# A change to a kernel

A Trainium2 kernel in Tile. Each change is traced through the code before it is run; then its result is given, and at the end why.

## The inputs

From the reference program:

~~~python
kernel_name = 'mk_conv_preact_d2_conv_nchw96_69f851'
~~~

The reference program's inputs, by name, type and shape:

~~~text
x: float32 [32, 96, 56, 56]
L0_conv_w1: float32 [576, 96, 1, 1]
L0_conv_b1: float32 [576]
L0_conv_g1: float32 [576]
L0_conv_be1: float32 [576]
L0_conv_m1: float32 [576]
L0_conv_v1: float32 [576]
L0_conv_w2: float32 [576, 1, 3, 3]
L0_conv_b2: float32 [576]
L0_conv_g2: float32 [576]
L0_conv_be2: float32 [576]
L0_conv_m2: float32 [576]
L0_conv_v2: float32 [576]
L0_conv_w3: float32 [96, 576, 1, 1]
L0_conv_b3: float32 [96]
L0_conv_g3: float32 [96]
L0_conv_be3: float32 [96]
L0_conv_m3: float32 [96]
L0_conv_v3: float32 [96]
L1_conv_conv0_w: float32 [32, 32, 3, 3]
L1_conv_conv0_b: float32 [32]
L1_conv_conv05_w: float32 [64, 64, 1, 1]
L1_conv_conv05_b: float32 [64]
L1_conv_conv1_w: float32 [64, 64, 1, 1]
L1_conv_conv1_b: float32 [64]
L1_conv_conv2_w: float32 [96, 96, 3, 3]
L1_conv_conv2_b: float32 [96]
L1_conv_alpha_w1: float32 [8, 32]
L1_conv_alpha_b1: float32 [8]
L1_conv_alpha_w2: float32 [1, 8]
L1_conv_alpha_b2: float32 [1]
L1_conv_gfreq_w1: float32 [8, 32]
L1_conv_gfreq_b1: float32 [8]
L1_conv_gfreq_w2: float32 [128, 8]
L1_conv_gfreq_b2: float32 [128]
L1_conv_gsp_w1: float32 [8, 32]
L1_conv_gsp_b1: float32 [8]
L1_conv_gsp_w2: float32 [64, 8]
L1_conv_gsp_b2: float32 [64]
L1_conv_gfft_w1: float32 [8, 32]
L1_conv_gfft_b1: float32 [8]
L1_conv_gfft_w2: float32 [128, 8]
L1_conv_gfft_b2: float32 [128]
~~~

## The kernel

This version passes the check below. Parts that the changes do not touch are left out, as marked.

~~~python
import math
from contextlib import ExitStack
import concourse.bass as bass
import concourse.tile as tile
from concourse import bass_isa, mybir
from concourse._compat import with_exitstack
from concourse.masks import make_identity
F32 = mybir.dt.float32
F32R = mybir.dt.float32r
BF16 = mybir.dt.bfloat16
FP8 = mybir.dt.float8e4
U8 = mybir.dt.uint8
U32 = mybir.dt.uint32
AF = mybir.ActivationFunctionType
ALU = mybir.AluOpType
AX = mybir.AxisListType
PSUM = bass.MemoryType.PSUM
C, H, W = 96, 56, 56
HW = H * W
HID = 576
NB = 5
NQ = HID // 32
HH, HN = H // 2, 14 * W // 2
PQ = 30
QS = (HH + 1) * PQ + 2
NCH = 7
CR = H // NCH
CN = CR * W
G = 32
L = 57
MAGIC = 1.5 * 2.0**23
TWO_PI = 6.283185
BN_EPS = 1e-5
SLACK = 0.3
GO_F, GO_T, GO_S, NGO = 0, 64, 128, 160
GI_FR, GI_FI, GI_S, GI_TR, GI_TI = 160, 288, 416, 544, 672
NG = 800
def blk(b):
    return 128 if b < NB - 1 else HID - 128 * (NB - 1)
def view(ap, offset, dims):
    return bass.AP(ap.tensor, ap.offset + offset, [list(ap.ap[0])] + [list(d) for d in dims])
class Step:
    def __init__(self, run, key=None, after=(), psum=None, until=None, **work):
        self.run, self.key, self.after, self.work = run, key, dict(after), work
        self.psum, self.until = psum, until
def arrange(streams, loose, buffers, lead, B):
    free = {"pe": 0.0}
    done = {}
# ... lines 49 to 53 left out
    def ready(x):
        return max([done[k] + lag for k, lag in x.after.items()], default=0.0)
    def stages(x):
        t = ready(x)
        if x.psum:
            t = max(t, held[x.psum][0])
        for eng, w in x.work.items():
            t = max(t, free.get(eng, 0.0))
            yield eng, t, t + w
            t += w
    def settle(x):
        lacking = [k for k in x.after if k not in done]
        if lacking:
            asleep.setdefault(lacking[0], []).append(x)
        else:
            awake.append(x)
    def issue(x):
        end = ready(x)
        for eng, t, end in list(stages(x)):
            free[eng] = end
            if x.psum and eng == x.until:
                held[x.psum] = held[x.psum][1:] + [end]
        x.run()
        if x.key is not None:
            done[x.key] = end
            for y in asleep.pop(x.key, []):
                settle(y)
# ... lines 81 to 95 left out
        _, _, n = min(options)
# ... lines 97 to 101 left out
def block_kernel(ctx: ExitStack, tc: tile.TileContext, out: bass.AP, a: dict):
    nc = tc.nc
    x_in = a["x"]
    B = x_in.shape[0]
    cp = ctx.enter_context(tc.tile_pool(name="const", bufs=1))
    xp = ctx.enter_context(tc.tile_pool(name="xp", bufs=3))
    p2 = ctx.enter_context(tc.tile_pool(name="p2", bufs=2))
    ps0 = ctx.enter_context(tc.tile_pool(name="ps0", bufs=2, space=PSUM))
    ps1 = ctx.enter_context(tc.tile_pool(name="ps1", bufs=4, space=PSUM))
    dp = ctx.enter_context(tc.tile_pool(name="dram", bufs=2, space=bass.MemoryType.DRAM))
    def bank(pool, name):
        return pool.tile([128, 512], F32, tag="bank", name=name)
    def pair(name):
        return ps0.tile([128, 2, 512], F32, tag="pair", name=name)
    xts = {}
    def load(i):
        xt = xp.tile([C, HW], F32, tag="x", name=f"x{i}")
        src = x_in[i].rearrange("c h w -> c (h w)")
        for at in range(0, HW, 2 * HN):
            nc.sync.dma_start(out=xt[:, at : at + 2 * HN], in_=src[:, at : at + 2 * HN])
        xts[i] = xt
    load(0)
    def const(name, eng=nc.scalar):
        src = a[name]
        t = cp.tile(list(src.shape), F32, tag=name, name=name)
        eng.dma_start(out=t, in_=src)
        return t
    gmat = const("gmat")
    with tc.tile_pool(name="prep", bufs=1) as pp:
        def load_tmp(name):
            src = a[name]
            t = pp.tile(list(src.shape), F32, tag=name, name=name)
            nc.scalar.dma_start(out=t, in_=src)
            return t
        def quantise(w, p, name, dst=None):
            nc.scalar.activation(w, w, AF.Tanh)
            mx = pp.tile([p, 1], F32, tag=f"mx{name}", name=f"mx{name}")
            nc.vector.tensor_reduce(mx, w, AX.X, ALU.max, apply_absolute_value=True)
            am = pp.tile([p, 1], F32, tag=f"am{name}", name=f"am{name}")
            nc.gpsimd.partition_all_reduce(am, mx, p, bass_isa.ReduceOp.max)
            rc = pp.tile([p, 1], F32, tag=f"rc{name}", name=f"rc{name}")
            nc.vector.tensor_scalar(am, am, 2.0, None, ALU.mult)
            nc.vector.reciprocal(rc, am)
            nc.vector.tensor_scalar(w, w, rc, 0.5, ALU.mult, ALU.add)
            nc.vector.tensor_scalar(w, w, 15.0, MAGIC, ALU.mult, ALU.add)
            nc.vector.tensor_scalar(w, w, MAGIC, 2.0, ALU.subtract, ALU.mult)
            nc.vector.tensor_scalar(w, w, 15.0, None, ALU.subtract)
            if dst is not None:
                nc.vector.tensor_copy(dst, w, saturate=False)
        w1 = cp.tile([C, 128 * NB], F32R, tag="w1r", name="w1r")
        nc.vector.memset(w1[:, HID:].bitcast(F32), 0.0)
        quantise(load_tmp("w1"), C, "1", w1[:, :HID])
        w2 = load_tmp("w2")
        quantise(w2, 128, "2")
        nc.vector.tensor_tensor(w2, w2, load_tmp("mask2"), ALU.mult)
        w3 = cp.tile([128, NB * C], FP8, tag="w3q", name="w3q")
        quantise(load_tmp("w3"), 128, "3", w3)
        eye = load_tmp("eye16")
        dw = []
        for g in range(NQ):
            d = cp.tile([128, 4, 64], FP8, tag=f"dw{g}", name=f"dw{g}")
            nc.vector.tensor_tensor(
                view(d.rearrange("p s m -> p (s m)"), 0, [[64, 4], [4, 16], [1, 4]]),
                view(w2, 16 * g, [[4, 4], [0, 16], [1, 4]]),
                view(eye, 0, [[0, 4], [1, 16], [0, 4]]),
                ALU.mult,
                saturate=False,
            )
            dw.append(d)
        v5 = load_tmp("vec576")
        v4 = load_tmp("vec32")
        v3 = load_tmp("vec96")
        def batchnorm(v, p, at, n, name):
            col = lambda k: v[:, at + k * n : at + (k + 1) * n]
            s = cp.tile([p, n], F32, tag=f"s{name}", name=f"s{name}")
            o = cp.tile([p, n], F32, tag=f"o{name}", name=f"o{name}")
            nc.vector.tensor_scalar(s, col(4), BN_EPS, None, ALU.add)
            nc.scalar.activation(s, s, AF.Sqrt)
            nc.vector.reciprocal(s, s)
            nc.vector.tensor_tensor(s, s, col(1), ALU.mult)
            nc.vector.tensor_tensor(o, col(0), col(3), ALU.subtract)
            nc.vector.tensor_tensor(o, o, s, ALU.mult)
            nc.vector.tensor_tensor(o, o, col(2), ALU.add)
            return s, o
        A1, B1 = batchnorm(v5, 128, 0, NB, "1")
        nc.vector.tensor_scalar(A1, A1, 16.0, None, ALU.mult)
        nc.vector.tensor_scalar(B1, B1, 16.0 * 15.0, 7.5, ALU.mult, ALU.add)
        A2, B2 = batchnorm(v4, 128, 0, NQ, "2")
# ... lines 190 to 193 left out
        def signed(name, factor):
            w = const(name)
            f = load_tmp(factor)
            nc.vector.tensor_tensor(w, w, f, ALU.mult)
            return w
        raw = load_tmp("wc")
        wc = cp.tile([C, 6, 3 * C], F32, tag="wcw", name="wcw")
        tap = lambda k: raw[:, 3 * C * k : 3 * C * (k + 1)]
        sm = pp.tile([C, 3 * C], F32, tag="wsum", name="wsum")
        nc.vector.tensor_scalar(wc[:, 0, :], tap(0), 1.0 / 4, None, ALU.mult)
        nc.gpsimd.tensor_copy(wc[:, 5, :], tap(2))
        nc.vector.tensor_tensor(sm, tap(0), tap(2), ALU.add)
        for k, op in ((1, ALU.add), (2, ALU.subtract)):
            nc.vector.tensor_tensor(wc[:, k, :], sm, tap(1), op)
            nc.vector.tensor_scalar(wc[:, k, :], wc[:, k, :], -1.0 / 6, None, ALU.mult)
# ... lines 209 to 213 left out
        bias1 = signed("bias1", "bcoef1")
        cw2 = signed("cw2", "coef2")
    p1 = ctx.enter_context(tc.tile_pool(name="p1", bufs=1))
    p3 = ctx.enter_context(tc.tile_pool(name="p3", bufs=3))
    ident32 = const("ident32")
    e2t, e2 = const("e2t"), const("e2")
    ee = const("ee")
# ... lines 221 to 227 left out
    mhalf = cp.tile([C, 1], F32, tag="mhalf", name="mhalf")
    nc.vector.memset(mhalf, -0.5)
    hids = []
    for k in range(2):
        t = cp.tile([128, 128], F32, tag=f"hid{k}", name=f"hid{k}")
        nc.gpsimd.memset(t, 0.0)
        nc.gpsimd.memset(t[G : G + 1], 1.0)
        hids.append(t)
    q1s = []
    for k in range(2):
        t = cp.tile([128, 4, QS], FP8, tag=f"q1s{k}", name=f"q1s{k}")
# ... lines 239 to 241 left out
    for b in range(NB):
        t = cp.tile([128, 4, 2 * HN], FP8, tag=f"q2_{b}", name=f"q2_{b}")
# ... lines 244 to 246 left out
    s0 = cp.tile([128, QS], F32, tag="s0", name="s0")
    nc.gpsimd.memset(s0, 0.0)
    cat = cp.tile([C, H + 2, W + 2], F32, tag="cat", name="cat")
    nc.gpsimd.memset(cat, 0.0)
    def group_stats(s, stats, name):
        def first():
            mv = p2.tile([C, 2], F32, tag="mv", name=f"mv{name}")
            st = p2.tile([C, 4], F32, tag="st", name=f"st{name}")
            mean, rstd, gap, d = (st[:, k : k + 1] for k in range(4))
            s["mean"], s["rstd"], s["gap"], s["dev"] = mean, rstd, gap, d
            nc.vector.bn_aggr(mv, stats().rearrange("p c s -> p (c s)"))
            pm = bank(ps1, f"pm{name}")
            nc.tensor.matmul(pm[:C, 0:1], gmat, mv[:, 0:1], start=True, stop=True)
            nc.vector.tensor_copy(mean, pm[:C, 0:1])
            nc.vector.tensor_tensor(d, mv[:, 0:1], mean, ALU.subtract)
            s["t"] = p2.tile([C, 1], F32, tag="gt", name=f"gt{name}")
            nc.vector.scalar_tensor_tensor(s["t"], d, d, mv[:, 1:2], ALU.mult, ALU.add)
        def second():
            pv = bank(ps1, f"pv{name}")
            nc.tensor.matmul(pv[:C, 0:1], gmat, s["t"], start=True, stop=True)
            ve = p2.tile([C, 1], F32, tag="ve", name=f"ve{name}")
            nc.vector.tensor_scalar(ve, pv[:C, 0:1], 1e-5, None, ALU.add)
            nc.gpsimd.tensor_tensor(s["rstd"], ve, mhalf, ALU.pow)
            nc.vector.tensor_tensor(s["gap"], s["dev"], s["rstd"], ALU.mult)
        return first, second
    def quant_act(ps, scale, offset, dst, whole):
        nc.scalar.activation(dst, ps, AF.Relu, bias=offset, scale=scale)
        w = whole.bitcast(U32)
        nc.vector.tensor_scalar(w, w, 4, 0x0F0F0F0F, ALU.logical_shift_right, ALU.bitwise_and)
    stats2 = {}
    loose = []
    def layer0(i):
        s = {"d": {}}
        def parity(u, half=None):
            if half is None:
                return view(xts[i], W * (u // 2) + u % 2, [[2 * W, HH], [2, HH]])
            return view(xts[i], W * (u // 2) + u % 2 + 2 * W * 14 * half, [[2 * W, 14], [2, HH]])
        first, second = group_stats(s, lambda: s["bn"], f"a{i}")
        def count(j):
            if j == 0:
                s["bn"] = p2.tile([C, NCH, 6], F32, tag="bn", name=f"bn{i}")
            nc.vector.bn_stats(s["bn"][:, j, :], xts[i][:, j * CN : (j + 1) * CN])
        def norm():
            mean, rstd = s["mean"], s["rstd"]
            stats2[i] = p2.tile([C, 8, 6], F32, tag="bn2", name=f"bn2{i}")
            ab = p2.tile([C, 2], F32, tag="ab", name=f"ab{i}")
            nc.vector.tensor_scalar(ab[:, 0:1], rstd, 1.0, None, ALU.add)
            nc.vector.tensor_scalar(ab[:, 1:2], mean, rstd, None, ALU.mult)
            nc.vector.tensor_tensor(ab[:, 1:2], B3, ab[:, 1:2], ALU.subtract)
            s["ab"] = ab
            s["hi"] = p1.tile([C, 4, 2 * HN], F32R, tag="hi", name=f"hi{i}")
            s["lo"] = p1.tile([C, 4, 2 * HN], F32R, tag="lo", name=f"lo{i}")
        def split(u):
            v = p1.tile([C, 2 * HN], F32, tag="v", name=f"v{i}_{u}")
            nc.vector.tensor_scalar(
                v.rearrange("p (h w) -> p h w", w=HH), parity(u), s["mean"], s["rstd"], ALU.subtract, ALU.mult
            )
            nc.scalar.copy(s["hi"][:, u, :], v)
            nc.gpsimd.tensor_tensor(s["lo"][:, u, :], v, s["hi"][:, u, :].bitcast(F32), ALU.subtract)
            if u == 3:
                nc.gpsimd.tensor_scalar(xts[i], xts[i], s["ab"][:, 0:1], s["ab"][:, 1:2], ALU.mult, ALU.add)
        def expand(b, u):
            k = blk(b)
            ps = pair(f"pe{i}_{b}_{u}")
            for half in range(2):
                for n, part in enumerate((s["hi"], s["lo"])):
                    nc.tensor.matmul(
                        ps[:, half, :HN],
                        w1[:, 128 * b : 128 * (b + 1)],
                        part[:, u, HN * half : HN * (half + 1)],
                        start=(n == 0),
                        stop=(n == 1),
                    )
            q = q1s[(NB * i + b) % 2]
            q = q[:k, u, :]
            dst = view(q.bitcast(U8), PQ * (u // 2) + u % 2, [[14 * PQ, 2], [PQ, 14], [1, HH]])
            src = ps[:k, :, :HN].rearrange("p a (h w) -> p a h w", w=HH)
            quant_act(src, A1[:k, b : b + 1], B1[:k, b : b + 1], dst, q)
        def leave(b, u):
            n = blk(b) // 32
            if u == 0:
                s["sd", b] = dp.tile([4, 16, 2 * n, QS], FP8, tag=f"sd{n}", name=f"sd{i}_{b}")
            q = q1s[(NB * i + b) % 2]
            nc.sync.dma_start(out=s["sd", b][u], in_=q[: blk(b), u, :])
        def enter(b, h):
            d = p3.tile([128, 4, QS], FP8, tag="d", name=f"d{i}_{b}_{h}")
            n = 4 * QS - 4
            src = s["sd", b][:, :, 4 * h : 4 * (h + 1), :].rearrange("u c g n -> (u c) (g n)")[:, :n]
            src = bass.AP(src.tensor, src.offset, [list(src.ap[0]), [1, 2], [1, n]])
            nc.sync.dma_start(out=d.rearrange("p g n -> p (g n)")[:, :n], in_=src)
            for g in range(2):
                s["d"][b, 2 * h + g] = d[:, 2 * g : 2 * g + 2, :]
        def depthwise(b, g):
            n = 4 * b + g
            ps = pair(f"pd{i}_{n}")
            for half in range(2):
                for y in range(2):
                    for t in range(2):
                        nc.tensor.matmul(
                            ps[64 * t : 64 * (t + 1), half, :HN],
                            dw[n][:, 2 * t + y, :],
                            view(s["d"][b, g][:, t, :], PQ * (14 * half + y), [[PQ, 14], [1, HH]]),
                            start=(y == 0),
                            stop=(y == 1),
                        )
            q = p3.tile([128, 2 * HN], FP8, tag="q2s", name=f"q2s{i}_{n}")
            quant_act(ps[:, :, :HN], A2[:, n : n + 1], B2[:, n : n + 1], q.bitcast(U8).rearrange("p (a n) -> p a n", n=HN), q)
            s["q", b, g] = q
        def leave2(b, g):
            n = blk(b) // 32
            if g == 0:
                s["gd", b] = dp.tile([n, 32, 4, 2 * HN], FP8, tag=f"gd{n}", name=f"gd{i}_{b}")
            nc.sync.dma_start(out=s["gd", b][g], in_=s["q", b, g])
        def enter2(b):
            nc.sync.dma_start(out=q2[b][: blk(b)], in_=s["gd", b].rearrange("g c u n -> (g c) u n"))
        def project(u):
            ps = pair(f"pp{i}_{u}")
            for half in range(2):
                for b in range(NB):
                    nc.tensor.matmul(
                        ps[:C, half, :HN],
                        w3[:, b * C : (b + 1) * C],
                        q2[b][:, u, HN * half : HN * (half + 1)],
                        start=(b == 0),
                        stop=(b == NB - 1),
                    )
            for half in range(2):
                part = parity(u, half)
                src = ps[:C, half, :HN].rearrange("p (h w) -> p h w", w=HH)
                nc.vector.scalar_tensor_tensor(part, src, A3, part, ALU.mult, ALU.add)
        def stats(j):
            nc.vector.bn_stats(stats2[i][:, j, :], xts[i][:, j * 392 : (j + 1) * 392])
        groups_of = lambda b: range(blk(b) // 32)
        K = lambda *k: (i,) + k
# ... lines 381 to 396 left out
        deep = [
            [
# ... lines 399 to 407 left out
                )
                for g in groups_of(b)
            ]
            for b in range(NB)
        ]
        tail = [
            Step(lambda u=u: project(u), after={K("in2", NB - 1): 2.6}, psum="pair", until="dve", pe=1.75, dve=1.25) for u in range(4)
        ]
        tail += [Step(lambda j=j: stats(j), K("stats", j), dve=0.55) for j in range(8)]
        q = list(body[0])
        for b in range(1, NB):
            q += body[b] + deep[b - 1]
        for b in range(NB):
            loose.extend([Step(lambda b=b, u=u: leave(b, u), K("out", b, u), {K("e", b, u): 0.0}, sp=0.6) for u in range(4)])
            for h in range(blk(b) // 64):
                loose.append(Step(lambda b=b, h=h: enter(b, h), K("in", b, h), {K("out", b, 3): 2.3}, sp=0.6))
            for g in groups_of(b):
                loose.append(Step(lambda b=b, g=g: leave2(b, g), K("out2", b, g), {K("w", b, g): 0.0}, sp=0.6))
            last = K("out2", b, blk(b) // 32 - 1)
            loose.append(Step(lambda b=b: enter2(b), K("in2", b), {last: 2.3}, sp=0.6))
        return head, q + deep[NB - 1] + tail
    def layer1(i):
        s = {}
        first, second = group_stats(s, lambda: stats2[i], f"b{i}")
        def norm():
            mean, rstd = s["mean"], s["rstd"]
            s["F"] = p1.tile([G * 3 + 2, HW], F32, tag="F", name=f"F{i}")
            nc.vector.tensor_scalar(
                s["F"][2 * G : 3 * G], xts[i][G : 2 * G], mean[G : 2 * G], rstd[G : 2 * G], ALU.subtract, ALU.mult
            )
        def leave_x(g):
            if g == 0:
                s["xd"] = dp.tile([G, HW], F32, tag="xd", name=f"xd{i}")
            nc.sync.dma_start(out=s["xd"][16 * g : 16 * (g + 1)], in_=s["F"][2 * G + 16 * g : 2 * G + 16 * (g + 1)])
        def enter_x(g):
            if g == 0:
                s["xh"] = p1.tile([2 * H, G // 2, W], F32, tag="h", name=f"xh{i}")
            for q in range(2):
                c = 16 * g + 8 * q
                src = s["xd"][c : c + 8].rearrange("c (h w) -> h c w", w=W)
                nc.sync.dma_start(out=s["xh"][H * q : H * (q + 1), 8 * g : 8 * (g + 1), :], in_=src)
        def norm1():
            mean, rstd = s["mean"], s["rstd"]
            s["T"] = p1.tile([128, HW], F32, tag="torus", name=f"torus{i}")
            nc.vector.tensor_scalar(s["T"][:G], xts[i][2 * G :], mean[2 * G :], rstd[2 * G :], ALU.subtract, ALU.mult)
        def norm0(u):
            mean, rstd = s["mean"], s["rstd"]
            nc.vector.tensor_scalar(
                view(s0[32 * u : 32 * u + 32], PQ * (u // 2) + u % 2, [[PQ, HH], [1, HH]]),
                view(xts[i][:G], W * (u // 2) + u % 2, [[2 * W, HH], [2, HH]]),
                mean[:G],
                rstd[:G],
                ALU.subtract,
                ALU.mult,
            )
        def hidden():
            ph = bank(ps1, f"ph{i}")
            nc.tensor.matmul(ph[:G, 0:1], mw1, s["gap"], start=True, stop=True)
            hid = hids[i % 2]
            nc.scalar.activation(hid[:G], view(ph[:G], 0, [[0, 128]]), AF.Relu, bias=mb1, scale=1.0)
            s["hid"] = hid
        def gate_row():
            hid = s["hid"]
            pg = bank(ps1, f"pg{i}")
            nc.tensor.matmul(pg[:, :NGO], hid, mw2[:, :NGO], start=True, stop=True)
            s["outer"] = p2.tile([128, NGO], F32, tag="outer", name=f"outer{i}")
            nc.scalar.activation(s["outer"], pg[:, :NGO], AF.Copy, scale=hid[:, 0:1])
            pa = bank(ps1, f"pa{i}")
            nc.tensor.matmul(pa[: 2 * L, 0:1], mwa, hid[:, 0:1], start=True, stop=True)
            s["al"] = p2.tile([2 * L, 1], F32, tag="al", name=f"al{i}")
            nc.scalar.activation(s["al"], pa[: 2 * L, 0:1], AF.Sigmoid, bias=mba, scale=1.0)
        def gates():
# ... lines 480 to 486 left out
            sg = p1.tile([128, 288], F32, tag="sg", name=f"sg{i}")
            nc.scalar.activation(sg, po[:, 0:288], AF.Sigmoid)
            tmp = p1.tile([128, 256], F32, tag="gtmp", name=f"gtmp{i}")
# ... lines 490 to 496 left out
            g1 = p2.tile([128, 64], F32, tag="g1", name=f"g1{i}")
            nc.vector.tensor_reduce(g1, view(tmp, 0, [[4, 64], [1, 4]]), AX.X, ALU.add)
            nc.vector.tensor_tensor(g1, g1, bias1, ALU.add)
            tm2 = p1.tile([128, 128], F32, tag="gtmp", name=f"gtm2{i}")
# ... lines 501 to 506 left out
            g2 = p2.tile([128, 32], F32, tag="g2", name=f"g2{i}")
            nc.vector.tensor_reduce(g2, view(tm2, 0, [[4, 32], [1, 4]]), AX.X, ALU.add)
            g0 = p1.tile([128, 512], F32, tag="g0", name=f"g0{i}")
# ... lines 510 to 514 left out
            tab = p2.tile([2 * L, 4, L], F32, tag="tab", name=f"tab{i}")
            rnd = p1.tile([2 * L, 4 * L], F32, tag="gtmp", name=f"rnd{i}")
# ... lines 517 to 524 left out
        def forward_h(g):
            if g == 0:
                s["u"] = p1.tile([2 * W, 16, L], F32, tag="u", name=f"u{i}")
            ps = bank(ps1, f"pf{i}_{g}")
            for k in range(4):
                c = 2 * (4 * g + k)
                lhs = s["xh"][:, c : c + 2, :].rearrange("p c w -> p (c w)")
                nc.tensor.matmul(ps[: 2 * W, 2 * L * k : 2 * L * (k + 1)], lhs, e2t, start=True, stop=True)
            dst = s["u"][:, 8 * g : 8 * g + 8, :].rearrange("p k l -> p (k l)")
            nc.scalar.copy(dst, ps[: 2 * W, : 8 * L])
        def forward_w(g):
            if g == 0:
                s["cs"] = p1.tile([2 * L, 17, 2, L], F32, tag="cs", name=f"cs{i}")
# ... lines 538 to 541 left out
            U = ps[: 2 * L, : 8 * L].rearrange("p (k l) -> p k l", l=L)
# ... lines 543 to 547 left out
        def inverse_w(g):
            if g == 0:
                s["v"] = p1.tile([2 * L, 17, 2 * W], F32, tag="u", name=f"v{i}")
            n = 4 if g < 4 else 1
            ps = bank(ps1, f"pi{i}_{g}")
            for k in range(n):
                lhs = s["cs"][:, 4 * g + k].rearrange("p q l -> p (q l)")
                nc.tensor.matmul(ps[: 2 * L, 2 * W * k : 2 * W * (k + 1)], lhs, e2, start=True, stop=True)
            dst = s["v"][:, 4 * g : 4 * g + n, :].rearrange("p k w -> p (k w)")
            nc.scalar.copy(dst, ps[: 2 * L, : 2 * W * n])
        def inverse_h(g):
            if g == 0:
                s["pq"] = p1.tile([2 * H, G + 1, W], F32, tag="h", name=f"pq{i}")
# ... lines 561 to 571 left out
        def leave_pq(g):
            n = 16 if g < 2 else 1
            s["pd", g] = dp.tile([2 * H, n, W], F32, tag=f"pd{g}", name=f"pd{i}_{g}")
            nc.sync.dma_start(out=s["pd", g], in_=s["pq"][:, 16 * g : 16 * g + n, :])
        def enter_pq(g):
            n = 16 if g < 2 else 1
            for q in range(2):
                at = G * q + 16 * g if g < 2 else 3 * G + q
                nc.sync.dma_start(
                    out=s["F"][at : at + n].rearrange("c (h w) -> c h w", w=W),
                    in_=s["pd", g][H * q : H * (q + 1)].rearrange("h c w -> c h w"),
                )
        def rows(j):
            return slice(1 + CR * j, 1 + CR * (j + 1))
        def mix_f(h):
            sq = p1.tile([128, 2, HN], F32, tag="Z", name=f"sq{i}_{h}")
# ... lines 588 to 604 left out
        def transpose(g):
            if g == 0:
                s["xt"] = p1.tile([2 * W, H // 2, G], F32, tag="xt", name=f"xt{i}")
            ps = bank(ps1, f"pt{i}_{g}")
            for k in range(14):
                at = (28 * g + 2 * k) * W
                nc.tensor.transpose(ps[: 2 * W, G * k : G * (k + 1)], s["T"][:G, at : at + 2 * W], ident32)
            dst = s["xt"][:, 14 * g : 14 * g + 14, :].rearrange("p k c -> p (k c)")
            nc.vector.tensor_copy(dst, ps[: 2 * W, : 14 * G])
# ... lines 614 to 628 left out
        def reverse(q):
            src, dst = s["T"][: 2 * G], s["T"][2 * G :]
            if q == 0:
                nc.gpsimd.tensor_copy(dst[:, 0:1], src[:, 0:1])
                nc.gpsimd.tensor_copy(dst[:, 1:W], view(src, W - 1, [[-1, W - 1]]))
                nc.gpsimd.tensor_copy(view(dst, W, [[W, H - 1]]), view(src, HW - W, [[-W, H - 1]]))
            h = max(14 * q, 1)
            n = 14 * q + 14 - h
            nc.scalar.copy(
                view(dst, W * h + 1, [[W, n], [1, W - 1]]), view(src, W * (H - h) + W - 1, [[-W, n], [-1, W - 1]])
            )
# ... lines 640 to 656 left out
        def spatial(half):
            ps = bank(ps1, f"ps{i}_{half}")
            for t in range(4):
                nc.tensor.matmul(
                    ps[:, :HN],
                    s["g0"][:, 128 * t : 128 * (t + 1)],
                    view(s0, PQ * (14 * half + t // 2) + t % 2, [[PQ, 14], [1, HH]]),
                    start=(t == 0),
                    stop=(t == 3),
                )
            for u in range(4):
                dst = view(
                    cat.rearrange("p h w -> p (h w)")[2 * G : C],
                    (W + 2) * (1 + 28 * half + u // 2) + 1 + u % 2,
                    [[2 * (W + 2), 14], [2, HH]],
                )
                src = ps[32 * u : 32 * u + 32, :HN].rearrange("p (h w) -> p h w", w=HH)
                nc.scalar.activation(dst, src, AF.Identity, bias=b0[2 * G : C], scale=1.0)
        catf = cat.rearrange("p h w -> p (h w)")
        def winograd(half, part):
            if part == 0:
                s["V", half] = p1.tile([C, 6, 7 * (W + 2)], F32, tag=("torus", "F")[half], name=f"V{i}_{half}")
                s["T"] = p1.tile([C, 4, 7 * (W + 2)], F32, tag="cs", name=f"T{i}_{half}")
            V, T = s["V", half], s["T"]
            pitch = W + 2
            d = lambda j: view(catf, pitch * (28 * half + j), [[4 * pitch, 7], [1, pitch]])
            rows3 = lambda t: t.rearrange("p (q w) -> p q w", w=pitch)
            t = lambda k: T[:, k, :]
            v = lambda k: V[:, k, :]
            def stt(o, a, f, b):
                nc.vector.scalar_tensor_tensor(o, a, f, b, ALU.mult, ALU.add)
            def tt(o, a, b, op=ALU.subtract):
                nc.vector.tensor_tensor(o, a, b, op)
            if part == 0:
                stt(rows3(t(0)), d(2), -4.0, d(4))
                stt(rows3(t(1)), d(1), -4.0, d(3))
                tt(v(1), t(0), t(1), ALU.add)
                tt(v(2), t(0), t(1))
            elif part == 1:
                tt(rows3(t(2)), d(4), d(2))
                tt(rows3(t(3)), d(3), d(1))
                stt(v(3), t(3), 2.0, t(2))
                stt(v(4), t(3), -2.0, t(2))
            else:
                tt(rows3(t(0)), d(0), d(2))
                stt(v(0), t(0), 4.0, t(2))
                tt(rows3(t(1)), d(5), d(3))
                stt(v(5), t(3), -4.0, t(1))
        def final(half, k):
            V = s["V", half][:, k, :].rearrange("p (q w) -> p q w", w=W + 2)
            ps = bank(ps1, f"pc{i}_{half}_{k}")
            for dx in range(3):
                nc.tensor.matmul(
                    ps[:C, :HN],
                    wc[:, k, C * dx : C * (dx + 1)],
                    V[:, :, dx : dx + W],
                    start=(dx == 0),
                    stop=(dx == 2),
                )
            m = ps[:C, :HN]
            if k in (1, 3):
                if k == 1:
                    s["mc"] = p1.tile([C, 2, HN], F32, tag="xt", name=f"mc{i}_{half}")
                c = s["mc"][:, k // 2, :]
                if k == 1:
                    nc.scalar.activation(c, m, AF.Identity, bias=bc, scale=1.0)
                else:
                    nc.scalar.copy(c, m)
                s["m"] = c
                return
            def row(j):
                return view(xts[i], W * (28 * half + j), [[4 * W, 7], [1, W]])
            t3 = lambda t: t.rearrange("p (q w) -> p q w", w=W)
            def add(j, t):
                nc.vector.tensor_tensor(row(j), row(j), t3(t), ALU.add)
            if k in (2, 4):
                if k == 2:
                    s["md"] = p1.tile([C, 4, HN], F32, tag="cs", name=f"md{i}_{half}")
                ad = s["md"][:, k - 2 : k, :]
                nc.vector.tensor_tensor(ad[:, 0, :], s["m"], m, ALU.add)
                nc.vector.tensor_tensor(ad[:, 1, :], s["m"], m, ALU.subtract)
            if k == 4:
                a, b, c, e = (s["md"][:, q, :] for q in range(4))
                y = p1.tile([C, 2, HN], F32, tag="Z", name=f"my{i}_{half}")
                for j, (f, u, v) in ((1, (2.0, e, b)), (2, (4.0, c, a))):
                    nc.vector.scalar_tensor_tensor(y[:, j - 1, :], u, f, v, ALU.mult, ALU.add)
                    add(j, y[:, j - 1, :])
                nc.vector.tensor_tensor(a, a, c, ALU.add)
                nc.vector.scalar_tensor_tensor(b, e, 8.0, b, ALU.mult, ALU.add)
                add(0, a)
                add(3, b)
            if k in (0, 5):
                j = 0 if k == 0 else 3
                nc.vector.tensor_tensor(row(j), row(j), t3(m), ALU.add)
        def store(half):
            dst = out[i].rearrange("c h w -> c (h w)")
            for at in range(4 * HN * half, 4 * HN * (half + 1), 2 * HN):
                nc.sync.dma_start(out=dst[:, at : at + 2 * HN], in_=xts[i][:, at : at + 2 * HN])
        def each(w, f, n):
            return [(w, lambda k=k: f(k)) for k in range(n)]
        K = lambda *k: (i, 1) + k
        S = Step
        q = [
            S(first, K("first"), {(i, "stats", 7): 0.3}, pe=0.2, dve=1.2),
            S(second, K("second"), {K("first"): 0.3}, pe=0.2, dve=0.4),
            S(norm, K("norm"), {K("second"): 1.2, (i - 1, 1, "c", 1, 5): 0.0} if i else {K("second"): 1.2}, dve=1.9),
            S(norm1, K("norm1"), dve=1.9),
            S(hidden, K("hidden"), {K("second"): 1.2}, pe=0.3, act=0.3),
        ]
        q += [S(lambda u=u: norm0(u), K("norm0"), dve=0.7) for u in range(4)]
# ... lines 767 to 822 left out
def _eigenvectors(n):
# ... lines 824 to 828 left out
    S = s[idx] + np.diag(np.fft.fft(s).real)
    r = n // 2
    P = np.zeros((n, n))
# ... lines 832 to 839 left out
    CS = P @ S @ P.T
# ... lines 841 to 847 left out
    E = np.zeros((n, n + 1))
# ... lines 849 to 851 left out
def _constants():
# ... lines 853 to 859 left out
    E = np.fft.fftshift(_eigenvectors(H), axes=1)
    e57 = np.zeros((L, W), f)
    e57[:55], e57[56] = E[:55], E[55]
    k["e2"], k["e2t"] = np.kron(np.eye(2), e57).astype(f), np.kron(np.eye(2), e57.T).astype(f)
    col = e57.astype(np.float64).sum(1)
    k["ee"] = np.tile(np.outer(col, col), (2, 1)).astype(f)
    n = np.arange(W)
    ker = np.zeros(W)
    ker[1::2] = 2.0 / W / np.tan(np.pi * n[1::2] / W)
    hil = ker[(n[:, None] - n[None, :]) % W]
    k["hil2"] = np.kron(np.eye(2), hil.T).astype(f)
    pat = np.zeros((128, W))
    pat[0, 0] = 1.0
    kk = np.arange(1, W // 2)
    pat[1] = -(2.0 / W) * np.sin(2 * np.pi * kk[:, None] * n / W).sum(0)
    k["pat"] = pat.astype(f)
    l = np.arange(L)
    sums = np.tile(l[:, None] + l[None, :], (2, 1))
    k["freq"] = np.concatenate([0.5 * sums, 0.5 * sums, 0.25 * sums, 0.25 * sums], axis=1).astype(f)
    k["turn"] = np.tile(np.array([0.25, 0.0, 0.25, 0.0]), (2 * L, 1)).astype(f)
    k["eye16"] = np.tile(np.repeat(np.eye(16, dtype=f), 2, axis=0), (4, 1))
    k["mask2"] = _taps(np.ones((HID, 3, 3), f))
    rr, ir, ri, ii = np.eye(4) / 2
    coef1 = np.zeros((4, 32, 2, 32, 4))
    for row, (re, im) in ((0, (rr - ii, ri + ir)), (1, (-ri - ir, rr - ii)), (2, (rr + ii, ir - ri))):
        coef1[row, :, 0], coef1[row, :, 1] = re, im
    k["coef1"] = coef1.reshape(128, 256).astype(f)
    bco = np.zeros((128, 2, 32))
    bco[96] = 1.0 / W
    bco[97, 0], bco[97, 1] = -1.0 / W, 1.0 / W
    k["bcoef1"] = bco.reshape(128, 64).astype(f)
    coef2 = np.zeros((4, 32, 32, 4))
    for rep, c in enumerate((rr + ii, ri - ir, rr - ii, ri + ir)):
        coef2[rep] = c
    k["coef2"] = coef2.reshape(128, 128).astype(f)
    return perm, k
def _groups():
    import numpy as np
    rows = []
    for b in range(NB):
        n = blk(b) // 32
        rows += [128 * b + 2 * n * np.arange(16)[None, :] + 2 * g + np.arange(2)[:, None] for g in range(n)]
    return np.stack(rows).reshape(NQ, 32)
def _rows():
    return _groups().reshape(-1)
def _taps(w):
    import numpy as np
    t = np.zeros((4, 16, 2, NQ, 2, 2, 4), np.float32)
    w = w[_groups()].reshape(NQ, 2, 16, 3, 3).transpose(2, 0, 1, 3, 4)
    for u in range(4):
        for sh in range(4):
            for o in range(4):
                dy = 2 * (sh // 2) - u // 2 - o // 2
                dx = 2 * (sh % 2) - u % 2 - o % 2
                if abs(dy) <= 1 and abs(dx) <= 1:
                    t[u, :, sh % 2, :, :, sh // 2, o] = w[:, :, :, dy + 1, dx + 1]
    return t.reshape(128, NQ * 16)
def _dense_taps(w):
    import numpy as np
    t = np.zeros((4, G, 4, 4, G), np.float32)
    for u in range(4):
        for sh in range(4):
            for o in range(4):
                dy = 2 * (sh // 2) - u // 2 - o // 2
                dx = 2 * (sh % 2) - u % 2 - o % 2
                if abs(dy) <= 1 and abs(dx) <= 1:
                    t[u, :, sh, o] = w[:, :, dy + 1, dx + 1].T
    return t.reshape(128, 512)
def _layout(inputs):
    import numpy as np
    f = np.float32
    perm, k = _constants()
    g0 = lambda n: np.asarray(inputs["L0_conv_" + n])
    g1 = lambda n: np.asarray(inputs["L1_conv_" + n])
    def hidden(v):
        p = np.zeros((NB * 128,) + v.shape[1:], f)
        p[:HID] = v
        return np.moveaxis(p.reshape((NB, 128) + v.shape[1:]), 0, 1)
    k["x"] = np.asarray(inputs["x"])
    k["w1"] = g0("w1")[:, :, 0, 0].T
    k["w2"] = _taps(g0("w2")[:, 0])
    k["w3"] = hidden(g0("w3")[:, _rows(), 0, 0].T).reshape(128, NB * C)
    names = ("b", "g", "be", "m", "v")
    k["vec576"] = np.stack([hidden(g0(n + "1")) for n in names], axis=1).reshape(128, 5 * NB)
    by32 = lambda v: np.repeat(v[_groups()].T, 4, axis=0)
    k["vec32"] = np.stack([by32(g0(n + "2")) for n in names], axis=1).reshape(128, 5 * NQ)
    k["vec96"] = np.stack([g0(n) for n in ("b3", "g3", "be3", "m3", "v3")], axis=1)
    def by_parts(w):
        return w[:, :, 0, 0].reshape(2, G, 2, G).transpose(3, 1, 2, 0).reshape(G, G, 4)
    cw1 = np.zeros((4, 32, 2, 32, 4), f)
    cw1[:] = by_parts(g1("conv05_w"))[None, :, None]
    k["cw1"] = cw1.reshape(128, 256)
    b = g1("conv05_b").reshape(2, G)
    bias1 = np.zeros((128, 2, 32), f)
    bias1[96], bias1[97] = b, b[::-1]
    k["bias1"] = bias1.reshape(128, 64)
    k["cw2"] = np.tile(by_parts(g1("conv1_w"))[None], (4, 1, 1, 1)).reshape(128, 128)
    k["bias2"] = np.zeros((128, G), f)
    k["bias2"][:2] = g1("conv1_b").reshape(2, G)
    mlps = ("alpha", "gfreq", "gsp", "gfft")
    start = {"alpha": G, "gfreq": G, "gsp": 0, "gfft": 2 * G}
# ... lines 961 to 972 left out
    for name, lo, hi, to in at:
# ... lines 974 to 980 left out
    k["mba"] = np.tile(g1("alpha_b2")[None], (2 * L, 1))
    k["w0p"] = _dense_taps(g1("conv0_w"))
    k["b0"] = np.tile(g1("conv0_b"), 3)[:, None]
# ... lines 984 to 986 left out
def kernel(**inputs):
# ... lines 988 to 992 left out
    for name, v in _layout(inputs).items():
        v = np.ascontiguousarray(v)
        arrays[f"in_{name}_dram"] = v
        args[name] = nc.dram_tensor(f"in_{name}_dram", v.shape, mybir.dt.from_np(v.dtype), kind="ExternalInput").ap()
    out = nc.dram_tensor("out_0_dram", arrays["in_x_dram"].shape, F32, kind="ExternalOutput").ap()
# ... lines 998 to 1002 left out
~~~

## The check

Each version is built for the chip and then run in the instruction-level simulator with its race detector on. The run must end, and the outputs must be finite and agree with the reference within bounds. A version can fail by a data race, a semaphore race, a deadlock, NaN or inf, wrong values, a read of memory that it has not written, or a refusal by the build. The simulator fills memory that was never written with NaN and refuses most reads of bytes that still belong to an earlier tile. Tile gives a tile its slot at its first write; tiles of one tag take their slots in the order in which the code first writes them, while other ready work may be reordered; a deadlock over slots is found when the kernel is built.

## Change 1, to the kernel above

~~~diff
--- before.py
+++ after.py
@@ -156,14 +156,14 @@
         nc.vector.tensor_tensor(w2, w2, load_tmp("mask2"), ALU.mult)
         w3 = cp.tile([128, NB * C], FP8, tag="w3q", name="w3q")
         quantise(load_tmp("w3"), 128, "3", w3)
-        eye = load_tmp("eye16")
+        eye = load_tmp("eye8")
         dw = []
         for g in range(NQ):
-            d = cp.tile([128, 4, 64], FP8, tag=f"dw{g}", name=f"dw{g}")
+            d = cp.tile([128, 4, 32], FP8, tag=f"dw{g}", name=f"dw{g}")
             nc.vector.tensor_tensor(
-                view(d.rearrange("p s m -> p (s m)"), 0, [[64, 4], [4, 16], [1, 4]]),
-                view(w2, 16 * g, [[4, 4], [0, 16], [1, 4]]),
-                view(eye, 0, [[0, 4], [1, 16], [0, 4]]),
+                view(d.rearrange("p s m -> p (s m)"), 0, [[32, 4], [4, 8], [1, 4]]),
+                view(w2, 16 * g, [[4, 4], [0, 8], [1, 4]]),
+                view(eye, 0, [[0, 4], [1, 8], [0, 4]]),
                 ALU.mult,
                 saturate=False,
             )
@@ -214,7 +214,8 @@
         bias1 = signed("bias1", "bcoef1")
         cw2 = signed("cw2", "coef2")
     p1 = ctx.enter_context(tc.tile_pool(name="p1", bufs=1))
-    p3 = ctx.enter_context(tc.tile_pool(name="p3", bufs=3))
+    p4 = ctx.enter_context(tc.tile_pool(name="p4", bufs=2))
+    p3 = ctx.enter_context(tc.tile_pool(name="p3", bufs=2))
     ident32 = const("ident32")
     e2t, e2 = const("e2t"), const("e2")
     ee = const("ee")
@@ -269,9 +270,10 @@
             nc.gpsimd.tensor_tensor(s["rstd"], ve, mhalf, ALU.pow)
             nc.vector.tensor_tensor(s["gap"], s["dev"], s["rstd"], ALU.mult)
         return first, second
-    def quant_act(ps, scale, offset, dst, whole):
+    def levels(ps, scale, offset, dst):
         nc.scalar.activation(dst, ps, AF.Relu, bias=offset, scale=scale)
-        w = whole.bitcast(U32)
+    def integers(q):
+        w = q.bitcast(U32)
         nc.vector.tensor_scalar(w, w, 4, 0x0F0F0F0F, ALU.logical_shift_right, ALU.bitwise_and)
     stats2 = {}
     loose = []
@@ -318,45 +320,55 @@
                         stop=(n == 1),
                     )
             q = q1s[(NB * i + b) % 2]
-            q = q[:k, u, :]
-            dst = view(q.bitcast(U8), PQ * (u // 2) + u % 2, [[14 * PQ, 2], [PQ, 14], [1, HH]])
+            dst = view(q[:k, u, :].bitcast(U8), PQ * (u // 2) + u % 2, [[14 * PQ, 2], [PQ, 14], [1, HH]])
             src = ps[:k, :, :HN].rearrange("p a (h w) -> p a h w", w=HH)
-            quant_act(src, A1[:k, b : b + 1], B1[:k, b : b + 1], dst, q)
-        def leave(b, u):
+            levels(src, A1[:k, b : b + 1], B1[:k, b : b + 1], dst)
+            if u % 2:
+                integers(q[:k, u - 1 : u + 1, :].rearrange("p u n -> p (u n)"))
+        def leave(b, r):
             n = blk(b) // 32
-            if u == 0:
-                s["sd", b] = dp.tile([4, 16, 2 * n, QS], FP8, tag=f"sd{n}", name=f"sd{i}_{b}")
+            if r == 0:
+                s["sd", b] = dp.tile([4, 8, 4 * n, QS], FP8, tag=f"sd{n}", name=f"sd{i}_{b}")
             q = q1s[(NB * i + b) % 2]
-            nc.sync.dma_start(out=s["sd", b][u], in_=q[: blk(b), u, :])
+            dst = s["sd", b][2 * r : 2 * r + 2].rearrange("u c g n -> (c g) u n")
+            nc.sync.dma_start(out=dst, in_=q[: blk(b), 2 * r : 2 * r + 2, :])
         def enter(b, h):
-            d = p3.tile([128, 4, QS], FP8, tag="d", name=f"d{i}_{b}_{h}")
-            n = 4 * QS - 4
-            src = s["sd", b][:, :, 4 * h : 4 * (h + 1), :].rearrange("u c g n -> (u c) (g n)")[:, :n]
-            src = bass.AP(src.tensor, src.offset, [list(src.ap[0]), [1, 2], [1, n]])
-            nc.sync.dma_start(out=d.rearrange("p g n -> p (g n)")[:, :n], in_=src)
+            d = p4.tile([128, 8, QS], FP8, tag="d", name=f"d{i}_{b}_{h}")
+            n = 8 * QS - 32
+            src = s["sd", b][:, :, 8 * h : 8 * (h + 1), :].rearrange("u c g n -> (u c) (g n)")[:, :n]
+            flat = d.rearrange("p g n -> p (g n)")[:, :n]
+            (pitch, _), row = flat.ap
+            for y in range(2):
+                part = bass.AP(src.tensor, src.offset + PQ * y, [list(src.ap[0]), [1, 2], [1, n]])
+                dst = bass.AP(flat.tensor, flat.offset + pitch * y, [[2 * pitch, 64], list(row)])
+                nc.sync.dma_start(out=dst, in_=part)
             for g in range(2):
-                s["d"][b, 2 * h + g] = d[:, 2 * g : 2 * g + 2, :]
+                s["d"][b, 2 * h + g] = d[:, 4 * g : 4 * g + 4, :]
         def depthwise(b, g):
             n = 4 * b + g
             ps = pair(f"pd{i}_{n}")
             for half in range(2):
-                for y in range(2):
-                    for t in range(2):
-                        nc.tensor.matmul(
-                            ps[64 * t : 64 * (t + 1), half, :HN],
-                            dw[n][:, 2 * t + y, :],
-                            view(s["d"][b, g][:, t, :], PQ * (14 * half + y), [[PQ, 14], [1, HH]]),
-                            start=(y == 0),
-                            stop=(y == 1),
-                        )
-            q = p3.tile([128, 2 * HN], FP8, tag="q2s", name=f"q2s{i}_{n}")
-            quant_act(ps[:, :, :HN], A2[:, n : n + 1], B2[:, n : n + 1], q.bitcast(U8).rearrange("p (a n) -> p a n", n=HN), q)
-            s["q", b, g] = q
-        def leave2(b, g):
+                for t in range(4):
+                    nc.tensor.matmul(
+                        ps[32 * t : 32 * (t + 1), half, :HN],
+                        dw[n][:, t, :],
+                        view(s["d"][b, g][:, t, :], PQ * 14 * half, [[PQ, 14], [1, HH]]),
+                        start=True,
+                        stop=True,
+                    )
+            if g % 2 == 0:
+                s["q", b] = p3.tile([128, 2, 2 * HN], FP8, tag="q2s", name=f"q2s{i}_{n}")
+            q = s["q", b]
+            dst = q[:, g % 2, :].bitcast(U8).rearrange("p (a n) -> p a n", n=HN)
+            levels(ps[:, :, :HN], A2[:, n : n + 1], B2[:, n : n + 1], dst)
+            if g % 2:
+                integers(q.rearrange("p g n -> p (g n)"))
+        def leave2(b, h):
             n = blk(b) // 32
-            if g == 0:
+            if h == 0:
                 s["gd", b] = dp.tile([n, 32, 4, 2 * HN], FP8, tag=f"gd{n}", name=f"gd{i}_{b}")
-            nc.sync.dma_start(out=s["gd", b][g], in_=s["q", b, g])
+            dst = s["gd", b][2 * h : 2 * h + 2].rearrange("g c u n -> (c u) g n")
+            nc.sync.dma_start(out=dst, in_=s["q", b])
         def enter2(b):
             nc.sync.dma_start(out=q2[b][: blk(b)], in_=s["gd", b].rearrange("g c u n -> (g c) u n"))
         def project(u):
@@ -418,12 +430,12 @@
         for b in range(1, NB):
             q += body[b] + deep[b - 1]
         for b in range(NB):
-            loose.extend([Step(lambda b=b, u=u: leave(b, u), K("out", b, u), {K("e", b, u): 0.0}, sp=0.6) for u in range(4)])
+            loose.extend([Step(lambda b=b, r=r: leave(b, r), K("out", b, r), {K("e", b, 2 * r + 1): 0.0}, sp=0.6) for r in range(2)])
             for h in range(blk(b) // 64):
-                loose.append(Step(lambda b=b, h=h: enter(b, h), K("in", b, h), {K("out", b, 3): 2.3}, sp=0.6))
-            for g in groups_of(b):
-                loose.append(Step(lambda b=b, g=g: leave2(b, g), K("out2", b, g), {K("w", b, g): 0.0}, sp=0.6))
-            last = K("out2", b, blk(b) // 32 - 1)
+                loose.append(Step(lambda b=b, h=h: enter(b, h), K("in", b, h), {K("out", b, 1): 2.3}, sp=1.1))
+            for h in range(blk(b) // 64):
+                loose.append(Step(lambda b=b, h=h: leave2(b, h), K("out2", b, h), {K("w", b, 2 * h + 1): 0.0}, sp=0.6))
+            last = K("out2", b, blk(b) // 64 - 1)
             loose.append(Step(lambda b=b: enter2(b), K("in2", b), {last: 2.3}, sp=0.6))
         return head, q + deep[NB - 1] + tail
     def layer1(i):
@@ -674,34 +686,30 @@
                 nc.scalar.activation(dst, src, AF.Identity, bias=b0[2 * G : C], scale=1.0)
         catf = cat.rearrange("p h w -> p (h w)")
         def winograd(half, part):
+            pitch = W + 2
+            n = 7 * pitch
             if part == 0:
-                s["V", half] = p1.tile([C, 6, 7 * (W + 2)], F32, tag=("torus", "F")[half], name=f"V{i}_{half}")
-                s["T"] = p1.tile([C, 4, 7 * (W + 2)], F32, tag="cs", name=f"T{i}_{half}")
-            V, T = s["V", half], s["T"]
-            pitch = W + 2
-            d = lambda j: view(catf, pitch * (28 * half + j), [[4 * pitch, 7], [1, pitch]])
-            rows3 = lambda t: t.rearrange("p (q w) -> p q w", w=pitch)
-            t = lambda k: T[:, k, :]
-            v = lambda k: V[:, k, :]
+                s["V", half] = p1.tile([C, 6, n], F32, tag=("torus", "F")[half], name=f"V{i}_{half}")
+                s["T"] = p1.tile([C, 4, n], F32, tag="cs", name=f"T{i}_{half}")
+                s["U"] = p1.tile([C, 7, 2 * pitch], F32, tag="Z", name=f"U{i}_{half}")
+            V, T, U = s["V", half], s["T"], s["U"]
+            d = lambda j, m: view(catf, pitch * (28 * half + j), [[4 * pitch, 7], [1, m * pitch]])
+            d4 = lambda j: view(catf, pitch * (28 * half + j), [[4 * pitch, 7], [pitch, 4], [1, pitch]])
             def stt(o, a, f, b):
                 nc.vector.scalar_tensor_tensor(o, a, f, b, ALU.mult, ALU.add)
-            def tt(o, a, b, op=ALU.subtract):
-                nc.vector.tensor_tensor(o, a, b, op)
             if part == 0:
-                stt(rows3(t(0)), d(2), -4.0, d(4))
-                stt(rows3(t(1)), d(1), -4.0, d(3))
-                tt(v(1), t(0), t(1), ALU.add)
-                tt(v(2), t(0), t(1))
+                stt(U, d(1, 2), -4.0, d(3, 2))
+                for k, op in ((1, ALU.add), (2, ALU.subtract)):
+                    v = V[:, k, :].rearrange("p (q w) -> p q w", w=pitch)
+                    nc.vector.tensor_tensor(v, U[:, :, pitch:], U[:, :, :pitch], op)
             elif part == 1:
-                tt(rows3(t(2)), d(4), d(2))
-                tt(rows3(t(3)), d(3), d(1))
-                stt(v(3), t(3), 2.0, t(2))
-                stt(v(4), t(3), -2.0, t(2))
+                by_row = view(T.rearrange("p k n -> p (k n)"), 0, [[pitch, 7], [n, 4], [1, pitch]])
+                nc.vector.tensor_tensor(by_row, d4(2), d4(0), ALU.subtract)
+                stt(V[:, 3, :], T[:, 1, :], 2.0, T[:, 2, :])
+                stt(V[:, 4, :], T[:, 1, :], -2.0, T[:, 2, :])
             else:
-                tt(rows3(t(0)), d(0), d(2))
-                stt(v(0), t(0), 4.0, t(2))
-                tt(rows3(t(1)), d(5), d(3))
-                stt(v(5), t(3), -4.0, t(1))
+                ends = view(V.rearrange("p k n -> p (k n)"), 0, [[5 * n, 2], [1, n]])
+                stt(ends, T[:, 0:2, :], -4.0, T[:, 2:4, :])
         def final(half, k):
             V = s["V", half][:, k, :].rearrange("p (q w) -> p q w", w=W + 2)
             ps = bank(ps1, f"pc{i}_{half}_{k}")
@@ -724,30 +732,27 @@
                     nc.scalar.copy(c, m)
                 s["m"] = c
                 return
-            def row(j):
-                return view(xts[i], W * (28 * half + j), [[4 * W, 7], [1, W]])
-            t3 = lambda t: t.rearrange("p (q w) -> p q w", w=W)
-            def add(j, t):
-                nc.vector.tensor_tensor(row(j), row(j), t3(t), ALU.add)
+            def rows(j, m=1):
+                return view(xts[i], W * (28 * half + j), [[4 * W, 7], [2 * W, m], [1, W]])
+            def twice(t):
+                return view(t, 0, [[W, 7], [0, 2], [1, W]])
+            once = lambda t: t.rearrange("p (q w) -> p q w", w=W)
             if k in (2, 4):
                 if k == 2:
                     s["md"] = p1.tile([C, 4, HN], F32, tag="cs", name=f"md{i}_{half}")
                 ad = s["md"][:, k - 2 : k, :]
                 nc.vector.tensor_tensor(ad[:, 0, :], s["m"], m, ALU.add)
                 nc.vector.tensor_tensor(ad[:, 1, :], s["m"], m, ALU.subtract)
-            if k == 4:
-                a, b, c, e = (s["md"][:, q, :] for q in range(4))
-                y = p1.tile([C, 2, HN], F32, tag="Z", name=f"my{i}_{half}")
-                for j, (f, u, v) in ((1, (2.0, e, b)), (2, (4.0, c, a))):
-                    nc.vector.scalar_tensor_tensor(y[:, j - 1, :], u, f, v, ALU.mult, ALU.add)
-                    add(j, y[:, j - 1, :])
-                nc.vector.tensor_tensor(a, a, c, ALU.add)
-                nc.vector.scalar_tensor_tensor(b, e, 8.0, b, ALU.mult, ALU.add)
-                add(0, a)
-                add(3, b)
+                if k == 2:
+                    for q in range(2):
+                        nc.vector.tensor_tensor(rows(q, 2), rows(q, 2), twice(ad[:, q, :]), ALU.add)
+                else:
+                    nc.vector.tensor_tensor(rows(0), rows(0), once(ad[:, 0, :]), ALU.add)
+                    for r, f in ((1, 2.0), (2, 4.0), (3, 8.0)):
+                        nc.vector.scalar_tensor_tensor(rows(r), once(ad[:, r % 2, :]), f, rows(r), ALU.mult, ALU.add)
             if k in (0, 5):
                 j = 0 if k == 0 else 3
-                nc.vector.tensor_tensor(row(j), row(j), t3(m), ALU.add)
+                nc.vector.tensor_tensor(rows(j), rows(j), once(m), ALU.add)
         def store(half):
             dst = out[i].rearrange("c h w -> c (h w)")
             for at in range(4 * HN * half, 4 * HN * (half + 1), 2 * HN):
@@ -877,7 +882,7 @@
     sums = np.tile(l[:, None] + l[None, :], (2, 1))
     k["freq"] = np.concatenate([0.5 * sums, 0.5 * sums, 0.25 * sums, 0.25 * sums], axis=1).astype(f)
     k["turn"] = np.tile(np.array([0.25, 0.0, 0.25, 0.0]), (2 * L, 1)).astype(f)
-    k["eye16"] = np.tile(np.repeat(np.eye(16, dtype=f), 2, axis=0), (4, 1))
+    k["eye8"] = np.tile(np.repeat(np.eye(8, dtype=f), 4, axis=0), (4, 1))
     k["mask2"] = _taps(np.ones((HID, 3, 3), f))
     rr, ir, ri, ii = np.eye(4) / 2
     coef1 = np.zeros((4, 32, 2, 32, 4))
@@ -898,21 +903,19 @@
     rows = []
     for b in range(NB):
         n = blk(b) // 32
-        rows += [128 * b + 2 * n * np.arange(16)[None, :] + 2 * g + np.arange(2)[:, None] for g in range(n)]
+        rows += [128 * b + 4 * n * np.arange(8)[None, :] + 4 * g + np.arange(4)[:, None] for g in range(n)]
     return np.stack(rows).reshape(NQ, 32)
-def _rows():
-    return _groups().reshape(-1)
 def _taps(w):
     import numpy as np
-    t = np.zeros((4, 16, 2, NQ, 2, 2, 4), np.float32)
-    w = w[_groups()].reshape(NQ, 2, 16, 3, 3).transpose(2, 0, 1, 3, 4)
+    t = np.zeros((4, 8, 4, NQ, 4, 4), np.float32)
+    w = w[_groups()].reshape(NQ, 4, 8, 3, 3).transpose(2, 0, 1, 3, 4)
     for u in range(4):
         for sh in range(4):
             for o in range(4):
                 dy = 2 * (sh // 2) - u // 2 - o // 2
                 dx = 2 * (sh % 2) - u % 2 - o % 2
                 if abs(dy) <= 1 and abs(dx) <= 1:
-                    t[u, :, sh % 2, :, :, sh // 2, o] = w[:, :, :, dy + 1, dx + 1]
+                    t[u, :, 2 * (sh % 2) + sh // 2, :, :, o] = w[:, :, :, dy + 1, dx + 1]
     return t.reshape(128, NQ * 16)
 def _dense_taps(w):
     import numpy as np
@@ -938,7 +941,7 @@
     k["x"] = np.asarray(inputs["x"])
     k["w1"] = g0("w1")[:, :, 0, 0].T
     k["w2"] = _taps(g0("w2")[:, 0])
-    k["w3"] = hidden(g0("w3")[:, _rows(), 0, 0].T).reshape(128, NB * C)
+    k["w3"] = hidden(g0("w3")[:, _groups().reshape(-1), 0, 0].T).reshape(128, NB * C)
     names = ("b", "g", "be", "m", "v")
     k["vec576"] = np.stack([hidden(g0(n + "1")) for n in names], axis=1).reshape(128, 5 * NB)
     by32 = lambda v: np.repeat(v[_groups()].T, 4, axis=0)
~~~

### Trace

1. Hunks in order.
 - dw/eye: `eye8`; `dw` tiles become [128, 4, 32].
 - Pools: new `p4` (bufs 2) for tag "d"; `p3` drops from 3 bufs to 2.
 - `quant_act` is split into `levels` (ACT) and `integers` (DVE).
 - `expand`: `integers` runs once per two planes.
 - `leave`: two DMAs instead of four; `sd` is [4, 8, 4n, QS].
 - `enter`: d is [128, 8, QS], filled by two DMAs on alternate partitions.
 - `depthwise`: four 32-column matmuls per half; one q2s tile holds two groups, under `s["q", b]`.
 - `leave2`: one DMA per two groups; the loose steps are rekeyed to match.
 - `winograd`: new tile U in tag "Z"; T is first written in part 1.
 - `final`: output rows are added at k=2 and k=4; the "Z" tile `my` is gone.
 - Host: `eye8`, `_groups`, `_taps`, and the `w3` order.

2. Are the `dw` shapes consistent? The output view [[32,4],[4,8],[1,4]] covers 128 bytes, the whole tile. `eye8` is 8 rows repeated 4 times, tiled 4 times: 128 x 8. Partition p = 4(8u+c)+tap selects c, and the output column is 4c+o. `w2` at 16g gives (t, o). Consistent.

3. Does `leave` fill `sd`? For blk 128, n=4 and `sd` is [4, 8, 16, 872]. Partition (c g) = 16c+g' merges with strides 16·872 and 872. r=0 writes planes 0,1 and r=1 writes planes 2,3. For blk 64, n=2 and 8·8 = 64 partitions. All bytes have a writer.

4. Does `enter` stay in bounds? n = 6976-32 = 6944. The last byte read in a row is 30+1+6943 = 6974, below 6976. The destination dim 0 steps two partitions, 64 of them, from 0 or 1; the last is 127. The Trainium skill's one-row step rule is stated for compute engines, and its DMA rule forbids partition steps only in later dims. Here the step is in dim 0. The order is p = 4(uc)+2x+y, which matches `2 * (sh % 2) + sh // 2` in `_taps`. The largest byte a matmul reads is 7·872+420+390+27 = 6941, below 6944, so the unwritten tail of d is not read.

5. Are the four matmuls legal? The outputs start at partitions 0, 32, 64 and 96 with M=32, K=128, N=392. The Trainium skill's tensor engine page allows column tiles at 0/32/64/96, and its PSUM page makes the zero region bank × quadrant. Each `start=True` therefore clears only its own quadrant, and nothing accumulates across matmuls. All 128 partitions are written before `levels`.

6. Do the channel orders agree? `_groups` gives 128b+4n·c+4g+t at index 8t+c. `sd` row c, column 4g+t is the same channel. PSUM partition 32t+4c+o matches `by32`, and `gd` as (c u) restores index 8t+c, which is the `w3` order. In `_taps` the assigned slice is [8, NQ, 4], equal to the transpose of the reshaped weights.

7. Are the `integers` words correct? Two planes of q1s are 1744 bytes, 436 words, starting at byte 0 or 1744. A q2s tile is 2·784 = 1568 bytes, 392 words. The mask removes bits that cross bytes. Each plane pair is shifted once after both planes are rewritten.

8. Winograd: U holds d3-4d1 and d4-4d2; their sum and difference are v1 and v2. T[k] = d(k+2)-d(k), so v3 = 2T1+T2, v4 = -2T1+T2, v0 = -4T0+T2 and v5 = -4T1+T3, as before. The highest cat row is 28+5+24 = 57 of 58. U's readers are all in part 0, so its "Z" slot frees at once.

9. `final`: k=2 adds a to rows 0,2 and b to rows 1,3. k=4 adds c, 2e, 4c and 8e to rows 0 to 3. The old sums were a+c, 2e+b, 4c+a and 8e+b. Equal. Each VectorE op has one PSUM input at most.

10. Slots of "d": enter(2,0), the fifth tile, waits for depthwise (1,0),(1,1). Those write the third q2s tile, which needs the first q2s tile's DMA. `body[2]` follows `deep[0]` in the stream, so that DMA's step is eligible earlier. No cycle shows. Space: d and q2s go from 10464+2352 to 13952+3136, dw saves 2304, and U exceeds sq by 112; the net growth is 2080 bytes. The total cannot be formed from the printed lines.

11. Which tile does `leave2` read? The old key was `s["q", b, g]`, one entry per group. The new line is `s["q", b] = p3.tile(...)` under `if g % 2 == 0`, so depthwise(b,2) rebinds the name that depthwise(b,0) made. `leave2(b, h)` looks up `s["q", b]` when it is run, with no h in the key. For blk 128, h=0 must run before depthwise(b,2) is traced.

12. Does the step order force that? leave2(b,0) is a loose step with `{K("w", b, 1): 0.0}`, so its ready time is the modelled end of depthwise(b,1), after its last engine. depthwise(b,2) sits next in the stream. Its start is bounded by `free["pe"]` and by `held["pair"][0]`. With two pair buffers, that is the release by depthwise(b,0). Nothing in the printed `after` sets names leave2(b,0) as a condition of depthwise(b,2).

13. Trip b=0, g=1 to 2: PE can begin group 2 when group 0 leaves PSUM, while group 1 is still in ACT and DVE. So its modelled start can precede leave2(0,0)'s ready time. If `arrange` issues by time, as the 2.3 lags and `ready` suggest, group 2 is traced first. Group 3 needs only group 1's PSUM release, which may also come before group 1's last stage ends. The selection lines are left out, so this order is not certain.

14. The consequence under that order: both `gd[0:2]` and `gd[2:4]` receive the tile of groups 2 and 3. Tile sees ordinary dependencies on that tile, so no race is raised. The first tile is written and never stored. `project` then multiplies the weights of groups 0 and 1 by other channels: finite and wrong. If leave2(0,0) falls between groups 2 and 3, half the tile is still unwritten at that read. Blocks 0 to 3 are exposed; block 4 has only h=0.

15. Forecast: arithmetic, layouts, PSUM and bounds close. The rebinding of `s["q", b]` is the one open fault. It depends on the issue order of `arrange`, and overlap of PE with the previous group's ACT and DVE makes the bad order likely. The most likely result is finite wrong values; an unwritten read is second, and a space refusal a smaller risk.

Verdict before the run: it gives wrong values (chance of passing: 42 in 100).

### Result

The version read memory that it had not written, or went out of bounds.

~~~text
RuntimeError: Attempt to read data for sbuf tensor q2s0_2_481 (id: 113) accessed memory that's partially uninitialized
~~~

## Trying a fix

Steps 11 and 14 found it: `q2s0_2_481` is the tile of image 0 with n = 2, block 0's second, read half written. Each pair needs its own entry; a pair index in the key supplies it whatever order `arrange` takes, unlike an added `after`.

~~~diff
--- before.py
+++ after.py
@@ -358,6 +358,6 @@
                     )
             if g % 2 == 0:
-                s["q", b] = p3.tile([128, 2, 2 * HN], FP8, tag="q2s", name=f"q2s{i}_{n}")
-            q = s["q", b]
+                s["q", b, g // 2] = p3.tile([128, 2, 2 * HN], FP8, tag="q2s", name=f"q2s{i}_{n}")
+            q = s["q", b, g // 2]
             dst = q[:, g % 2, :].bitcast(U8).rearrange("p (a n) -> p a n", n=HN)
             levels(ps[:, :, :HN], A2[:, n : n + 1], B2[:, n : n + 1], dst)
@@ -369,5 +369,5 @@
                 s["gd", b] = dp.tile([n, 32, 4, 2 * HN], FP8, tag=f"gd{n}", name=f"gd{i}_{b}")
             dst = s["gd", b][2 * h : 2 * h + 2].rearrange("g c u n -> (c u) g n")
-            nc.sync.dma_start(out=dst, in_=s["q", b])
+            nc.sync.dma_start(out=dst, in_=s["q", b, h])
         def enter2(b):
             nc.sync.dma_start(out=q2[b][: blk(b)], in_=s["gd", b].rearrange("g c u n -> (g c) u n"))
~~~

`leave2(b, h)` waits in the step list for `K("w", b, 2 * h + 1)`, so both halves of its own pair are written before its DMA is traced. No tile is added and the space is unchanged. The first pair now stays live until its store, so a third pair may wait for it with two slots; no cycle through the sync queue shows. Later arithmetic was never reached, though steps 4 to 9 check it, so a pass is likely. Chance of passing: 87 in 100.

The patched version passed the check.

The run confirms that each pair keeps its own tile until `leave2` looks it up; the patched version was not run on a chip. It cures the fault, adds no ordering entry and gives up nothing of the change. The two hunks were tested together, so neither is proven alone. An added `after` on the steps of the next pair could also serve, but it would tie their issue to the store, and their lines are left out.

## Why change 1 failed

The deciding rule is that a dictionary entry is looked up when the step is run, while Tile orders the conflicting accesses it is given in the order in which they are traced. It cannot supply a write traced after the read. Before the change, the key `s["q", b, g]` gave every group its own entry, so later groups could be issued first without changing what `leave2` read.

A chip would be harmed too (not run): `gd` rows for group 0 would get group 2's bytes, not yet shifted by `integers`, and those for group 1 whatever the slot held.

The trace in hindsight. Steps 11 and 12 found the real cause, and step 14 named the order that failed. Step 15 ranked it below wrong values. Step 13 leaned the wrong way, though it called the order not certain: it let group 3 also be traced before leave2(0,0), because group 1's PSUM release "may also come before group 1's last stage ends".

That treats groups 2 and 3 alike. With two "pair" buffers, group 2's PSUM wait is for group 0's release, while leave2(0,0) is ready only at the end of group 1. Group 3 waits for group 1's release through `t = max(t, held[x.psum][0])`, a stage of the same step whose end makes leave2(0,0) ready. Step 13's "needs only" also drops the wait for `free["pe"]`, which step 12 had named for group 2. The printed lines do not settle which of the two is issued first, so the order between the groups deserved at least equal weight; an unwritten half is caught at the read, before any output is compared.

The sums of steps 4, 7 and 10 recount correctly, padding aside. The patched version passed with the rest of the change in place, so no second fault showed; the trace named the space refusal only as a risk.

To carry over. When a change merges per-group tiles under one dictionary key and the reader is a separately scheduled step, check whether the key still holds the same tile when that step runs, and try the order in which the reader falls between the new tile's two half writes.
